# A change to a kernel

A Trainium2 kernel in raw Bass. Each change is traced through the code before it is run; then its result is given, and at the end why.

## The inputs

From the reference program:

~~~python
kernel_name = 'mk_conv_preact_d1_conv_nhwc256_5f45c2'
_drawn_inputs = setup_inputs
def setup_inputs(seed: int = 0):
    np.random.seed(seed)
    _w = jnp.asarray
    def _rec_inputs():
        import jax
        import jax.numpy as jnp
        _gk = jax.random.key(seed)
        x = -8.268e-05 + 0.9999 * jax.random.normal(jax.random.fold_in(_gk, 1), (16, 112, 112, 256), jnp.float32)
        return x
    x = _rec_inputs()
    def _L0_conv_setup():
        import jax, jax.numpy as jnp
        import numpy as np
        @jax.custom_vjp
        def ste_sign(x):
            return jnp.where(x >= 0, jnp.ones((), x.dtype), -jnp.ones((), x.dtype))
        def _ste_fwd(x):
            return (ste_sign(x), x)
        def _ste_bwd(x, g):
            return (g * (jnp.abs(x) <= 1).astype(g.dtype),)
        ste_sign.defvjp(_ste_fwd, _ste_bwd)
        key = jax.random.key(seed)
        k1, k2 = jax.random.split(key)
        x = jax.random.normal(k1, (16, 112, 112, 256), dtype=jnp.float32)
        kernel = jax.random.normal(k2, (3, 3, 256, 1), dtype=jnp.float32) * 0.1
        return {'x': x, 'kernel': kernel}
    _L0_conv_all = _L0_conv_setup()
    _L0_conv_in = {k: v for k, v in _L0_conv_all.items() if k in ('kernel', )}
    del _L0_conv_all
    return {
        "x": x,
        "L0_conv_kernel": _L0_conv_in["kernel"],
    }
def setup_inputs(seed=0):
    import zlib
    import numpy as np
    out = dict(_drawn_inputs(seed))
    spreads = {}
    factors = {}
    for name, (base, spread) in spreads.items():
        noise = np.random.default_rng([zlib.crc32(name.encode()), seed]).standard_normal(out[name].shape)
        drawn = base * np.exp(spread * noise) if base else spread * noise
        out[name] = jnp.asarray(drawn.astype(out[name].dtype))
    for name, factor in factors.items():
        out[name] = (out[name] * factor).astype(out[name].dtype)
    return out
~~~

## The kernel

This version passes the check below.

~~~python
from contextlib import ExitStack
import concourse.bass as bass
from concourse import mybir
F32 = mybir.dt.float32
FP8 = mybir.dt.float8e4
U8 = mybir.dt.uint8
U32 = mybir.dt.uint32
ALU = mybir.AluOpType
ACT = mybir.ActivationFunctionType
IMAGES, H, W, C = 16, 112, 112, 256
TAPS = 3
GC = 8
QC = 4
QUADS = GC // QC
HALVES = 2
HC = C // HALVES
GROUPS = HC // GC
SIDES = 2
SW = W // SIDES
CHUNKS = 4
CW = W // CHUNKS
PAIR = 2
PAIRS = GROUPS // PAIR
PC = PAIR * GC
HALF_STEPS = SIDES * PAIRS
STEPS = HALVES * HALF_STEPS
SUMS = SIDES * HALVES * GROUPS
MEANS = HALVES * PAIRS
LEAD = 2
SIGN_BUFS = 4
SIGN_BYTES = PC * (SW + 1)
CONV_BUFS = 3
MATS = TAPS * GC
FULL = 128
GROUP_BYTES = MATS * H + FULL - H
PERIOD = 4
FIRST = 1
def conv_preact(nc: bass.Bass, x: bass.AP, kern: bass.AP, out: bass.AP):
    kern_rows = kern.rearrange("a b c m -> a (b c m)")
    x_rows = x.rearrange("b h w c -> (b h) w c")
    out_rows = out.rearrange("b h w c -> (b h) w c")
    TC = TAPS * C
    with ExitStack() as ctx:
        def sb(name, shape, dt):
            return ctx.enter_context(nc.sbuf_tensor(name, shape, dt))
        def sem(name):
            return ctx.enter_context(nc.semaphore(name))
        pixels = sb("pixels", [FULL, SIDES, SW + 1, 3, HC], F32)
        bands = sb("bands", [H, GROUPS * GROUP_BYTES], FP8)
        pattern = sb("pattern", [H, C // GC, MATS, PERIOD], FP8)
        signs = sb("signs", [H, SIGN_BUFS, SIGN_BYTES], FP8)
        sums = sb("sums", [H, SIDES, HALVES, GROUPS], F32)
        means = sb("means", [H, HALVES, GROUPS], F32)
        unread = sb("unread", [H, 2, SW, GC], U8)
        averager = sb("averager", [H, H], F32)
        in_band = sb("in_band", [H, H], F32)
        mask = sb("mask", [H, H], U8)
        conv = [ctx.enter_context(nc.psum_tensor(f"conv{i}", [FULL, GC * FULL], F32))
                for i in range(CONV_BUFS)]
        averages = [ctx.enter_context(nc.psum_tensor(f"averages{q}", [H, 512], F32))
                    for q in range(2)]
        loaded = [sem(f"loaded{s}") for s in range(SIDES)]
        first_stored = [sem(f"first_stored{j}") for j in range(CHUNKS)]
        second_stored = [sem(f"second_stored{j}") for j in range(CHUNKS)]
        taps_cleared = sem("taps_cleared")
        taps_loaded = sem("taps_loaded")
        averager_ready = sem("averager_ready")
        mask_step = sem("mask_step")
        pads_ready = sem("pads_ready")
        pattern_step = sem("pattern_step")
        bands_ready = sem("bands_ready")
        edge_saved = sem("edge_saved")
        sums_ready = sem("sums_ready")
        averages_ready = sem("averages_ready")
        means_ready = sem("means_ready")
        signs_ready = sem("signs_ready")
        conv_ready = sem("conv_ready")
        added = sem("added")
        taps = bands[:, 0:PERIOD * TC * 4].bitcast(F32).rearrange("p (x j) -> p x j", x=PERIOD)
        band_words = bands[:, :].bitcast(U32).rearrange("p (g n) -> p g n", g=GROUPS)
        pattern_words = pattern[:, :, :, :].rearrange("p g m b -> p g (m b)").bitcast(U32)
        mask_words = mask[:, :].bitcast(U32)
        PW = PERIOD // 4
        def second(odd):
            return 0 if odd else 2
        def side_signs(s):
            return signs[:, s % SIGN_BUFS, :].rearrange("p (q w c) -> p q w c", q=PC // QC, c=QC)
        def columns(side):
            return slice(side, side + SW)
        def place(half, odd):
            return FIRST if half == 0 else second(odd)
        block = ctx.enter_context(nc.Block())
        @block.sync
        def _(sp):
            def chunk(j):
                side = j // 2
                return side, slice(side + j % 2 * CW, side + (j % 2 + 1) * CW)
            def load(i, j):
                rows = H
                side, cols = chunk(j)
                low = 0 if i % 2 else 1
                sp.dma_start(pixels[0:rows, side, cols, low:low + 2, :],
                             x_rows[i * H:i * H + rows, j * CW:(j + 1) * CW, :].rearrange(
                                 "r w (t c) -> r w t c", t=HALVES)).then_inc(loaded[side], 16)
            def store(i, j, at, half, stored):
                side, cols = chunk(j)
                sp.dma_start(out_rows[i * H:(i + 1) * H, j * CW:(j + 1) * CW,
                                      half * HC:(half + 1) * HC],
                             pixels[0:H, side, cols, at, :]).then_inc(stored[j], 16)
            def store_second(i):
                sp.wait_ge(added, STEPS * (i + 1))
                for j in range(CHUNKS):
                    store(i, j, second(i % 2), 1 - i % 2, second_stored)
            load(0, 0)
            sp.wait_ge(taps_cleared, 2)
            for r in range(PERIOD):
                rows = taps[r:H:PERIOD, :, :]
                for dh_hi, dh_lo in (((0, 0), (1, 2)) if r == PERIOD - 1 else
                                     ((0, 1), (2, 2)) if r == 0 else ((0, 2),)):
                    places = range((r + 1 - dh_lo) % PERIOD, (r + 1 - dh_hi) % PERIOD + 1)
                    src = kern_rows[dh_lo:(dh_hi - 1 if dh_hi else None):-1, :]
                    sp.dma_start(rows[:, places[0]:places[-1] + 1, :],
                                 src.unsqueeze(0).to_broadcast([H // PERIOD, len(places), TC])
                                 ).then_inc(taps_loaded, 16)
            for j in range(1, CHUNKS):
                load(0, j)
            for i in range(IMAGES):
                if i:
                    store_second(i - 1)
                for side in range(SIDES):
                    sp.wait_ge(added, STEPS * i + PAIRS * (side + 1))
                    here = range(side * 2, side * 2 + 2)
                    for j in here:
                        store(i, j, FIRST, i % 2, first_stored)
                    if i + 1 < IMAGES:
                        for j in here:
                            sp.wait_ge(first_stored[j], 16 * (i + 1))
                            if i:
                                sp.wait_ge(second_stored[j], 16 * i)
                            load(i + 1, j)
            store_second(IMAGES - 1)
            for j in range(CHUNKS):
                sp.wait_ge(first_stored[j], 16 * IMAGES)
                sp.wait_ge(second_stored[j], 16 * IMAGES)
        @block.gpsimd
        def _(pool):
            nc.gpsimd.memset(taps[:, 0:PERIOD // 2, :], 0.0).then_inc(taps_cleared, 1)
            nc.gpsimd.memset(averager[:, :], 1.0 / (H * W * GC)).then_inc(averager_ready, 1)
            nc.gpsimd.memset(in_band[:, :], 255.0).then_inc(mask_step, 1)
            pool.wait_ge(mask_step, 1)
            nc.gpsimd.affine_select(out=in_band[:, :], in_=in_band[:, :], compare_op=ALU.is_ge,
                                    fill=0.0, base=1, pattern=[[1, H]],
                                    channel_multiplier=-1).then_inc(mask_step, 1)
            pool.wait_ge(mask_step, 2)
            nc.gpsimd.affine_select(out=in_band[:, :], in_=in_band[:, :], compare_op=ALU.is_ge,
                                    fill=0.0, base=1, pattern=[[-1, H]],
                                    channel_multiplier=1).then_inc(mask_step, 1)
            pool.wait_ge(mask_step, 3)
            nc.gpsimd.tensor_copy(mask[:, :], in_band[:, :]).then_inc(mask_step, 1)
        @block.scalar
        def _(act):
            def side_sums(i, side, k, at, after_first):
                for g in range(GROUPS):
                    n = k * GROUPS + g
                    if after_first or n >= 2:
                        act.wait_ge(sums_ready, i * SUMS + n - 1)
                    nc.scalar.activation(unread[:, g % 2, :, :],
                                         pixels[0:H, side, columns(side), at,
                                                g * GC:(g + 1) * GC],
                                         ACT.Copy,
                                         accum_out=sums[:, side, k % HALVES, g:g + 1]
                                         ).then_inc(sums_ready, 1)
                    if side == SIDES - 1 and g % PAIR == PAIR - 1:
                        half, q = k % HALVES, g // PAIR
                        act.wait_ge(averages_ready, i * MEANS + half * PAIRS + q + 1)
                        nc.scalar.copy(means[:, half, q * PAIR:(q + 1) * PAIR],
                                       averages[q % 2][:, 0:PAIR]).then_inc(means_ready, 1)
            def image(i, odd, after_first=True):
                both = slice(0, 2) if odd else slice(1, 3)
                act.wait_ge(loaded[0], 16 * 2 * (i + 1))
                if after_first:
                    act.wait_ge(signs_ready, (i - 1) * STEPS + HALF_STEPS)
                nc.scalar.copy(pixels[0:H, 1, 0, both, :],
                               pixels[0:H, 0, SW - 1, both, :]).then_inc(edge_saved, 1)
                side_sums(i, 0, 0, FIRST, after_first)
                side_sums(i, 0, 1, second(odd), after_first)
                act.wait_ge(loaded[1], 16 * 2 * (i + 1))
                nc.scalar.copy(pixels[0:H, 0, SW, both, :],
                               pixels[0:H, 1, 1, both, :]).then_inc(edge_saved, 1)
                side_sums(i, 1, 2, FIRST, after_first)
                if after_first:
                    act.wait_ge(signs_ready, i * STEPS)
                side_sums(i, 1, 3, second(odd), after_first)
            image(0, False, after_first=False)
            image(1, True)
            with act.Fori(1, IMAGES // 2) as r:
                for odd in range(2):
                    image(r * 2 + odd, odd)
        @block.tensor
        def _(pe):
            pe.wait_ge(averager_ready, 1)
            pe.wait_ge(pads_ready, 1)
            def pair_averages(i, half, q):
                pe.wait_ge(sums_ready, i * SUMS + (HALVES + half) * GROUPS + PAIR * (q + 1))
                for side in range(SIDES):
                    average = nc.tensor.matmul(averages[q % 2][:, 0:PAIR], averager[:, :],
                                               sums[:, side, half, q * PAIR:(q + 1) * PAIR],
                                               start=side == 0, stop=side == SIDES - 1)
                average.then_inc(averages_ready, 1)
            def channel(sums_to, moving, g, c, side):
                for dw in (1, 0, 2):
                    at = g * GROUP_BYTES + (dw * GC + c) * H
                    lo = max(0, 1 - dw - side)
                    hi = min(SW, SW + 2 - dw - side)
                    off = dw - 1 + side
                    product = nc.tensor.matmul(sums_to[:, lo:hi], bands[:, at:at + FULL],
                                               moving[:, lo + off:hi + off],
                                               start=dw == 1, stop=dw == 2)
                return product
            def step(i, s, after_first):
                half, side, q = s // HALF_STEPS, s // PAIRS % SIDES, s % PAIRS
                if half and side == 0:
                    pe.wait_ge(bands_ready, GROUPS * (i + 1) + PAIR * (q + 1))
                elif s < PAIRS and not after_first:
                    pe.wait_ge(bands_ready, PAIR * (q + 1))
                pe.wait_ge(signs_ready, i * STEPS + s + 1)
                if s >= CONV_BUFS:
                    pe.wait_ge(added, i * STEPS + s + 1 - CONV_BUFS)
                elif after_first:
                    pe.wait_ge(added, i * STEPS)
                pe.nop(nofuse=True)
                sums_to = conv[s % CONV_BUFS][:, :].rearrange("p (c w) -> p c w", c=PC)
                for c in range(PC):
                    product = channel(sums_to[:, c, :], side_signs(s)[:, c // QC, :, c % QC],
                                      q * PAIR + c // GC, c % GC, side)
                product.then_inc(conv_ready, 1)
            def image(i, after_first=True):
                pair_averages(i, 0, 0)
                pair_averages(i, 0, 1)
                for s in range(STEPS):
                    step(i, s, after_first)
                    if s + 2 < PAIRS:
                        pair_averages(i, 0, s + 2)
                    elif PAIRS <= s < HALF_STEPS:
                        pair_averages(i, 1, s - PAIRS)
            image(0, after_first=False)
            image(1)
            with pe.Fori(1, IMAGES // 2) as r:
                for odd in range(2):
                    image(r * 2 + odd)
        @block.vector
        def _(dve):
            nc.vector.memset(taps[:, PERIOD // 2:, :], 0.0).then_inc(taps_cleared, 1)
            dve.wait_ge(taps_loaded, 16 * (PERIOD + 2))
            nc.vector.tensor_scalar(taps[:, :, :], taps[:, :, :], 0.0, 4.0,
                                    ALU.is_ge, ALU.mult).then_inc(pattern_step, 1)
            dve.wait_ge(pattern_step, 1)
            for dw in range(TAPS):
                nc.vector.tensor_scalar(
                    pattern[:, :, dw * GC:(dw + 1) * GC, :],
                    taps[:, :, dw * C:(dw + 1) * C].rearrange("p x (g c) -> p g c x", c=GC),
                    2.0, None, ALU.subtract, saturate=False).then_inc(pattern_step, 1)
            dve.wait_ge(pattern_step, 1 + TAPS)
            pads = band_words[:, :, MATS * H // 4:]
            nc.vector.memset(pads, 0).then_inc(pads_ready, 1)
            dve.wait_ge(mask_step, 4)
            def build(half, g):
                dst = band_words[:, g, 0:MATS * H // 4].rearrange("p (m a b) -> p m a b",
                                                                  m=MATS, b=PW)
                src = pattern_words[:, half * GROUPS + g, :].rearrange("p (m b) -> p m b", b=PW)
                src = src.unsqueeze(2).to_broadcast([H, MATS, H // PERIOD, PW])
                msk = mask_words.rearrange("p (a b) -> p a b", b=PW)
                msk = msk.unsqueeze(1).to_broadcast([H, MATS, H // PERIOD, PW])
                nc.vector.tensor_tensor(dst, msk, src, ALU.bitwise_and).then_inc(bands_ready, 1)
            def sign(i, s, odd):
                half, side, q = s // HALF_STEPS, s // PAIRS % SIDES, s % PAIRS
                if side == 0:
                    dve.wait_ge(means_ready, i * MEANS + half * PAIRS + q + 1)
                    dve.nop(nofuse=True)
                for k in range(PAIR):
                    g = q * PAIR + k
                    src = pixels[0:H, side, :, place(half, odd), g * GC:(g + 1) * GC]
                    compared = nc.vector.tensor_scalar(
                        side_signs(s)[:, k * QUADS:(k + 1) * QUADS, :, :],
                        src.rearrange("p w (q c) -> p q w c", c=QC),
                        means[:, half, g:g + 1], 0.5, ALU.is_ge, ALU.subtract, saturate=False)
                compared.then_inc(signs_ready, 1)
            def add(i, s, odd):
                half, side, q = s // HALF_STEPS, s // PAIRS % SIDES, s % PAIRS
                dve.wait_ge(conv_ready, i * STEPS + s + 1)
                here = pixels[0:H, side, columns(side), place(half, odd), q * PC:(q + 1) * PC]
                result = conv[s % CONV_BUFS][0:H, :].rearrange("p (c w) -> p w c", c=PC)
                nc.vector.tensor_tensor(here, here, result[:, 0:SW, :],
                                        ALU.add).then_inc(added, 1)
            def image(i, odd):
                dve.wait_ge(edge_saved, SIDES * (i + 1))
                for s in range(LEAD):
                    sign(i, s, odd)
                for s in range(STEPS):
                    if s + LEAD < STEPS:
                        sign(i, s + LEAD, odd)
                    ahead = s + 1 - HALF_STEPS
                    if s == HALF_STEPS:
                        for g in range(PAIR):
                            build(1 - odd, g)
                    if 0 < ahead < PAIRS:
                        for g in range(ahead * PAIR, (ahead + 1) * PAIR):
                            build(1 - odd, g)
                    add(i, s, odd)
            for g in range(GROUPS):
                build(0, g)
            for i in range(2):
                image(i, i)
            with dve.Fori(1, IMAGES // 2) as r:
                for odd in range(2):
                    image(r * 2 + odd, odd)
def kernel(x, L0_conv_kernel):
    import numpy as np
    import concourse.bacc as bacc
    from concourse.bass_utils import run_bass_kernel_spmd
    nc = bacc.Bacc("TRN2", target_bir_lowering=False, num_devices=1, dynamic_dma_scratch_size=1024)
    arrays = {"x_dram": np.ascontiguousarray(x), "kern_dram": np.ascontiguousarray(L0_conv_kernel)}
    ins = [nc.dram_tensor(n, a.shape, mybir.dt.from_np(a.dtype), kind="ExternalInput").ap()
           for n, a in arrays.items()]
    out = nc.dram_tensor("out_dram", x.shape, F32, kind="ExternalOutput").ap()
    conv_preact(nc, *ins, out)
    r = run_bass_kernel_spmd(nc, [arrays], core_ids=[0])
    return r.results[0]["out_dram"]
~~~

## The check

Each version is built for the chip and then run in the instruction-level simulator with its race detector on. The run must end, and the outputs must be finite and agree with the reference within bounds. A version can fail by a data race, a semaphore race, a deadlock, NaN or inf, wrong values, a read of memory that it has not written, or a refusal by the build. The simulator fills memory that was never written with NaN and refuses most reads of bytes that still belong to an earlier tile.

## Change 1, to the kernel above

~~~diff
--- before.py
+++ after.py
@@ -5,6 +5,7 @@
 FP8 = mybir.dt.float8e4
 U8 = mybir.dt.uint8
 U32 = mybir.dt.uint32
+I32 = mybir.dt.int32
 ALU = mybir.AluOpType
 ACT = mybir.ActivationFunctionType
 IMAGES, H, W, C = 16, 112, 112, 256
@@ -13,55 +14,56 @@
 QC = 4
 QUADS = GC // QC
 HALVES = 2
-HC = C // HALVES
-GROUPS = HC // GC
+GROUPS = C // GC
+HALF_GROUPS = GROUPS // HALVES
 SIDES = 2
 SW = W // SIDES
-CHUNKS = 4
-CW = W // CHUNKS
+SLOTS = 3
+PIECES = 8
+CW = SW // PIECES
+STORE_LEAD = 3
 PAIR = 2
 PAIRS = GROUPS // PAIR
+HALF_PAIRS = PAIRS // HALVES
 PC = PAIR * GC
-HALF_STEPS = SIDES * PAIRS
-STEPS = HALVES * HALF_STEPS
-SUMS = SIDES * HALVES * GROUPS
-MEANS = HALVES * PAIRS
+STEPS = SIDES * PAIRS
+SUMS = SIDES * GROUPS
 LEAD = 2
-SIGN_BUFS = 4
+SIGN_BUFS = 3
 SIGN_BYTES = PC * (SW + 1)
 CONV_BUFS = 3
 MATS = TAPS * GC
 FULL = 128
 GROUP_BYTES = MATS * H + FULL - H
-PERIOD = 4
-FIRST = 1
+PERIOD = 8
+ROUND = 3
 def conv_preact(nc: bass.Bass, x: bass.AP, kern: bass.AP, out: bass.AP):
     kern_rows = kern.rearrange("a b c m -> a (b c m)")
     x_rows = x.rearrange("b h w c -> (b h) w c")
     out_rows = out.rearrange("b h w c -> (b h) w c")
     TC = TAPS * C
+    LOAD_ROWS = FULL
     with ExitStack() as ctx:
         def sb(name, shape, dt):
             return ctx.enter_context(nc.sbuf_tensor(name, shape, dt))
         def sem(name):
             return ctx.enter_context(nc.semaphore(name))
-        pixels = sb("pixels", [FULL, SIDES, SW + 1, 3, HC], F32)
-        bands = sb("bands", [H, GROUPS * GROUP_BYTES], FP8)
-        pattern = sb("pattern", [H, C // GC, MATS, PERIOD], FP8)
+        slots = sb("slots", [FULL, SLOTS, SW + 1, C], F32)
+        bands = sb("bands", [H, HALF_GROUPS * GROUP_BYTES], FP8)
+        pattern = sb("pattern", [H, GROUPS, MATS, PERIOD], FP8)
         signs = sb("signs", [H, SIGN_BUFS, SIGN_BYTES], FP8)
-        sums = sb("sums", [H, SIDES, HALVES, GROUPS], F32)
-        means = sb("means", [H, HALVES, GROUPS], F32)
-        unread = sb("unread", [H, 2, SW, GC], U8)
-        averager = sb("averager", [H, H], F32)
-        in_band = sb("in_band", [H, H], F32)
-        mask = sb("mask", [H, H], U8)
+        sums = sb("sums", [H, SIDES, GROUPS], F32)
+        means = sb("means", [H, GROUPS], F32)
+        unread = sb("unread", [H, 2, 1, GC], U8)
+        averager = sb("averager", [H, 1], F32)
+        word_mask = sb("word_mask", [H, H // 4], I32)
         conv = [ctx.enter_context(nc.psum_tensor(f"conv{i}", [FULL, GC * FULL], F32))
                 for i in range(CONV_BUFS)]
-        averages = [ctx.enter_context(nc.psum_tensor(f"averages{q}", [H, 512], F32))
-                    for q in range(2)]
-        loaded = [sem(f"loaded{s}") for s in range(SIDES)]
-        first_stored = [sem(f"first_stored{j}") for j in range(CHUNKS)]
-        second_stored = [sem(f"second_stored{j}") for j in range(CHUNKS)]
+        averages = ctx.enter_context(nc.psum_tensor("averages", [H, 512], F32))
+        left_loaded = sem("left_loaded")
+        edge_loaded = sem("edge_loaded")
+        right_loaded = sem("right_loaded")
+        stored = [[sem(f"stored{s}_{k}") for k in range(PIECES)] for s in range(SIDES)]
         taps_cleared = sem("taps_cleared")
         taps_loaded = sem("taps_loaded")
         averager_ready = sem("averager_ready")
@@ -69,49 +71,62 @@
         pads_ready = sem("pads_ready")
         pattern_step = sem("pattern_step")
         bands_ready = sem("bands_ready")
-        edge_saved = sem("edge_saved")
+        edges_saved = sem("edges_saved")
         sums_ready = sem("sums_ready")
         averages_ready = sem("averages_ready")
         means_ready = sem("means_ready")
         signs_ready = sem("signs_ready")
         conv_ready = sem("conv_ready")
         added = sem("added")
-        taps = bands[:, 0:PERIOD * TC * 4].bitcast(F32).rearrange("p (x j) -> p x j", x=PERIOD)
-        band_words = bands[:, :].bitcast(U32).rearrange("p (g n) -> p g n", g=GROUPS)
-        pattern_words = pattern[:, :, :, :].rearrange("p g m b -> p g (m b)").bitcast(U32)
-        mask_words = mask[:, :].bitcast(U32)
+        TAP_BYTES = PERIOD * TC * 4
+        taps = bands[:, 0:TAP_BYTES].bitcast(F32).rearrange("p (x j) -> p x j", x=PERIOD)
+        spare_bytes = 4 * (H + H // 4 + PERIOD)
+        spare = bands[:, TAP_BYTES:TAP_BYTES + spare_bytes].bitcast(F32)
+        place_mask = bands[:, TAP_BYTES + spare_bytes:TAP_BYTES + spare_bytes + PERIOD].bitcast(U8)
+        in_band, in_word, in_place = (spare[:, 0:H], spare[:, H:H + H // 4],
+                                      spare[:, H + H // 4:])
+        band_words = bands[:, :].bitcast(U32).rearrange("p (g n) -> p g n", g=HALF_GROUPS)
+        band_ints = bands[:, :].bitcast(I32).rearrange("p (g n) -> p g n", g=HALF_GROUPS)
+        pattern_words = pattern[:, :, :, :].rearrange("p g m b -> p (g m b)").bitcast(U32)
+        pattern_ints = pattern[:, :, :, :].rearrange("p g m b -> p g (m b)").bitcast(I32)
         PW = PERIOD // 4
-        def second(odd):
-            return 0 if odd else 2
-        def side_signs(s):
-            return signs[:, s % SIGN_BUFS, :].rearrange("p (q w c) -> p q w c", q=PC // QC, c=QC)
+        def slot_of(image, side):
+            return (SIDES * image + side) % SLOTS
         def columns(side):
             return slice(side, side + SW)
-        def place(half, odd):
-            return FIRST if half == 0 else second(odd)
+        def step_of(s):
+            side, t = s // PAIRS, s % PAIRS
+            return side, (t + HALF_PAIRS * side) % PAIRS
+        def step_signs(s):
+            return signs[:, s % SIGN_BUFS, :].rearrange("p (q w c) -> p q w c", q=PC // QC, c=QC)
         block = ctx.enter_context(nc.Block())
         @block.sync
         def _(sp):
-            def chunk(j):
-                side = j // 2
-                return side, slice(side + j % 2 * CW, side + (j % 2 + 1) * CW)
-            def load(i, j):
-                rows = H
-                side, cols = chunk(j)
-                low = 0 if i % 2 else 1
-                sp.dma_start(pixels[0:rows, side, cols, low:low + 2, :],
-                             x_rows[i * H:i * H + rows, j * CW:(j + 1) * CW, :].rearrange(
-                                 "r w (t c) -> r w t c", t=HALVES)).then_inc(loaded[side], 16)
-            def store(i, j, at, half, stored):
-                side, cols = chunk(j)
-                sp.dma_start(out_rows[i * H:(i + 1) * H, j * CW:(j + 1) * CW,
-                                      half * HC:(half + 1) * HC],
-                             pixels[0:H, side, cols, at, :]).then_inc(stored[j], 16)
-            def store_second(i):
-                sp.wait_ge(added, STEPS * (i + 1))
-                for j in range(CHUNKS):
-                    store(i, j, second(i % 2), 1 - i % 2, second_stored)
-            load(0, 0)
+            def piece(side, k):
+                return (slice(side + k * CW, side + (k + 1) * CW),
+                        slice(side * SW + k * CW, side * SW + (k + 1) * CW))
+            def load(i, side, k):
+                rows = LOAD_ROWS if i < IMAGES - 1 else H
+                cols, at = piece(side, k)
+                landed = (left_loaded if side == 0 else edge_loaded if k == 0 else right_loaded)
+                sp.dma_start(slots[0:rows, slot_of(i, side), cols, :],
+                             x_rows[i * H:i * H + rows, at, :]).then_inc(landed, 16)
+            def store(i, side, k):
+                cols, at = piece(side, k)
+                sp.dma_start(out_rows[i * H:(i + 1) * H, at, :],
+                             slots[0:H, slot_of(i, side), cols, :]).then_inc(stored[side][k], 16)
+            def turn(i, side, ahead):
+                sp.wait_ge(added, STEPS * i + PAIRS * (side + 1))
+                for k in range(PIECES + STORE_LEAD):
+                    if k < PIECES:
+                        store(i, side, k)
+                    n = k - STORE_LEAD
+                    if n >= 0 and ahead < IMAGES:
+                        sp.wait_ge(stored[side][n], 16 * (i + 1))
+                        if side == 0 and n + 1 < PIECES:
+                            sp.wait_ge(stored[side][n + 1], 16 * (i + 1))
+                        load(ahead, 1 - side, n)
+            load(0, 0, 0)
             sp.wait_ge(taps_cleared, 2)
             for r in range(PERIOD):
                 rows = taps[r:H:PERIOD, :, :]
@@ -122,89 +137,110 @@
                     sp.dma_start(rows[:, places[0]:places[-1] + 1, :],
                                  src.unsqueeze(0).to_broadcast([H // PERIOD, len(places), TC])
                                  ).then_inc(taps_loaded, 16)
-            for j in range(1, CHUNKS):
-                load(0, j)
+            for i, side in ((0, 0), (0, 1), (1, 0)):
+                for k in range(1 if (i, side) == (0, 0) else 0, PIECES):
+                    load(i, side, k)
             for i in range(IMAGES):
-                if i:
-                    store_second(i - 1)
-                for side in range(SIDES):
-                    sp.wait_ge(added, STEPS * i + PAIRS * (side + 1))
-                    here = range(side * 2, side * 2 + 2)
-                    for j in here:
-                        store(i, j, FIRST, i % 2, first_stored)
-                    if i + 1 < IMAGES:
-                        for j in here:
-                            sp.wait_ge(first_stored[j], 16 * (i + 1))
-                            if i:
-                                sp.wait_ge(second_stored[j], 16 * i)
-                            load(i + 1, j)
-            store_second(IMAGES - 1)
-            for j in range(CHUNKS):
-                sp.wait_ge(first_stored[j], 16 * IMAGES)
-                sp.wait_ge(second_stored[j], 16 * IMAGES)
+                turn(i, 0, i + 1)
+                turn(i, 1, i + 2)
+            for side in range(SIDES):
+                for k in range(PIECES):
+                    sp.wait_ge(stored[side][k], 16 * IMAGES)
         @block.gpsimd
         def _(pool):
             nc.gpsimd.memset(taps[:, 0:PERIOD // 2, :], 0.0).then_inc(taps_cleared, 1)
             nc.gpsimd.memset(averager[:, :], 1.0 / (H * W * GC)).then_inc(averager_ready, 1)
-            nc.gpsimd.memset(in_band[:, :], 255.0).then_inc(mask_step, 1)
+            nc.gpsimd.memset(in_band, 255.0)
+            nc.gpsimd.memset(in_word, 1.0).then_inc(mask_step, 1)
             pool.wait_ge(mask_step, 1)
-            nc.gpsimd.affine_select(out=in_band[:, :], in_=in_band[:, :], compare_op=ALU.is_ge,
-                                    fill=0.0, base=1, pattern=[[1, H]],
+            nc.gpsimd.affine_select(out=in_band, in_=in_band, compare_op=ALU.is_ge,
+                                    fill=0.0, base=1, pattern=[[1, H]], channel_multiplier=-1)
+            nc.gpsimd.affine_select(out=in_word, in_=in_word, compare_op=ALU.is_ge,
+                                    fill=0.0, base=4, pattern=[[4, H // 4]],
                                     channel_multiplier=-1).then_inc(mask_step, 1)
             pool.wait_ge(mask_step, 2)
-            nc.gpsimd.affine_select(out=in_band[:, :], in_=in_band[:, :], compare_op=ALU.is_ge,
-                                    fill=0.0, base=1, pattern=[[-1, H]],
+            nc.gpsimd.affine_select(out=in_band, in_=in_band, compare_op=ALU.is_ge,
+                                    fill=0.0, base=1, pattern=[[-1, H]], channel_multiplier=1)
+            nc.gpsimd.affine_select(out=in_word, in_=in_word, compare_op=ALU.is_ge,
+                                    fill=0.0, base=1, pattern=[[-4, H // 4]],
                                     channel_multiplier=1).then_inc(mask_step, 1)
             pool.wait_ge(mask_step, 3)
-            nc.gpsimd.tensor_copy(mask[:, :], in_band[:, :]).then_inc(mask_step, 1)
+            nc.gpsimd.tensor_copy(word_mask[:, :], in_word).then_inc(mask_step, 1)
+            pool.wait_ge(mask_step, 4)
+            pool.wait_ge(pattern_step, 5 + TAPS)
+            def build(g):
+                dst = band_ints[:, g % HALF_GROUPS, 0:MATS * H // 4].rearrange(
+                    "p (m a b) -> p m a b", m=MATS, b=PW)
+                src = pattern_ints[:, g, :].rearrange("p (m b) -> p m b", b=PW)
+                src = src.unsqueeze(2).to_broadcast([H, MATS, H // PERIOD, PW])
+                msk = word_mask[:, :].rearrange("p (a b) -> p a b", b=PW)
+                msk = msk.unsqueeze(1).to_broadcast([H, MATS, H // PERIOD, PW])
+                nc.gpsimd.tensor_tensor(dst, src, msk, ALU.mult).then_inc(bands_ready, 1)
+            def image(i):
+                for side in range(SIDES):
+                    for t in range(HALF_PAIRS):
+                        pool.wait_ge(conv_ready, i * STEPS + side * PAIRS + t + 1)
+                        for k in range(PAIR):
+                            build((1 - side) * HALF_GROUPS + t * PAIR + k)
+            for g in range(HALF_GROUPS):
+                build(g)
+            image(0)
+            with pool.Fori(0, (IMAGES - 1) // ROUND) as r:
+                for j in range(ROUND):
+                    image(r * ROUND + j + 1)
         @block.scalar
         def _(act):
-            def side_sums(i, side, k, at, after_first):
+            def side_sums(i, j, side, after_first):
+                def save_means(q):
+                    act.wait_ge(averages_ready, i * PAIRS + q + 1)
+                    nc.scalar.copy(means[:, q * PAIR:(q + 1) * PAIR],
+                                   averages[:, q % 2 * PAIR:(q % 2 + 1) * PAIR]
+                                   ).then_inc(means_ready, 1)
                 for g in range(GROUPS):
-                    n = k * GROUPS + g
+                    n = side * GROUPS + g
                     if after_first or n >= 2:
                         act.wait_ge(sums_ready, i * SUMS + n - 1)
-                    nc.scalar.activation(unread[:, g % 2, :, :],
-                                         pixels[0:H, side, columns(side), at,
-                                                g * GC:(g + 1) * GC],
-                                         ACT.Copy,
-                                         accum_out=sums[:, side, k % HALVES, g:g + 1]
+                    nc.scalar.activation(unread[:, g % 2, :, :].to_broadcast([H, SW, GC]),
+                                         slots[0:H, slot_of(j, side), columns(side),
+                                               g * GC:(g + 1) * GC],
+                                         ACT.Copy, accum_out=sums[:, side, g:g + 1]
                                          ).then_inc(sums_ready, 1)
-                    if side == SIDES - 1 and g % PAIR == PAIR - 1:
-                        half, q = k % HALVES, g // PAIR
-                        act.wait_ge(averages_ready, i * MEANS + half * PAIRS + q + 1)
-                        nc.scalar.copy(means[:, half, q * PAIR:(q + 1) * PAIR],
-                                       averages[q % 2][:, 0:PAIR]).then_inc(means_ready, 1)
-            def image(i, odd, after_first=True):
-                both = slice(0, 2) if odd else slice(1, 3)
-                act.wait_ge(loaded[0], 16 * 2 * (i + 1))
-                if after_first:
-                    act.wait_ge(signs_ready, (i - 1) * STEPS + HALF_STEPS)
-                nc.scalar.copy(pixels[0:H, 1, 0, both, :],
-                               pixels[0:H, 0, SW - 1, both, :]).then_inc(edge_saved, 1)
-                side_sums(i, 0, 0, FIRST, after_first)
-                side_sums(i, 0, 1, second(odd), after_first)
-                act.wait_ge(loaded[1], 16 * 2 * (i + 1))
-                nc.scalar.copy(pixels[0:H, 0, SW, both, :],
-                               pixels[0:H, 1, 1, both, :]).then_inc(edge_saved, 1)
-                side_sums(i, 1, 2, FIRST, after_first)
+                    if side == 1 and g % PAIR == PAIR - 1:
+                        q = g // PAIR
+                        if q == 0:
+                            save_means(0)
+                        elif q > 1:
+                            save_means(q - 1)
+                if side == 1:
+                    save_means(PAIRS - 1)
+            def image(i, j, after_first=True):
+                act.wait_ge(left_loaded, 16 * PIECES * (i + 1))
+                side_sums(i, j, 0, after_first)
+                act.wait_ge(edge_loaded, 16 * (i + 1))
+                left, right = slot_of(j, 0), slot_of(j, 1)
+                nc.scalar.copy(slots[0:H, right, 0, :], slots[0:H, left, SW - 1, :])
+                nc.scalar.copy(slots[0:H, left, SW, :], slots[0:H, right, 1, :]
+                               ).then_inc(edges_saved, 1)
+                act.wait_ge(right_loaded, 16 * (PIECES - 1) * (i + 1))
                 if after_first:
                     act.wait_ge(signs_ready, i * STEPS)
-                side_sums(i, 1, 3, second(odd), after_first)
-            image(0, False, after_first=False)
-            image(1, True)
-            with act.Fori(1, IMAGES // 2) as r:
-                for odd in range(2):
-                    image(r * 2 + odd, odd)
+                side_sums(i, j, 1, after_first)
+            image(0, 0, after_first=False)
+            with act.Fori(0, (IMAGES - 1) // ROUND) as r:
+                for j in range(ROUND):
+                    image(r * ROUND + j + 1, (j + 1) % ROUND)
         @block.tensor
         def _(pe):
             pe.wait_ge(averager_ready, 1)
             pe.wait_ge(pads_ready, 1)
-            def pair_averages(i, half, q):
-                pe.wait_ge(sums_ready, i * SUMS + (HALVES + half) * GROUPS + PAIR * (q + 1))
+            def pair_averages(i, q):
+                pe.wait_ge(sums_ready, i * SUMS + GROUPS + PAIR * (q + 1))
+                if q >= 2:
+                    pe.wait_ge(means_ready, i * PAIRS + q - 1)
                 for side in range(SIDES):
-                    average = nc.tensor.matmul(averages[q % 2][:, 0:PAIR], averager[:, :],
-                                               sums[:, side, half, q * PAIR:(q + 1) * PAIR],
+                    average = nc.tensor.matmul(averages[:, q % 2 * PAIR:(q % 2 + 1) * PAIR],
+                                               averager[:, :].to_broadcast([H, H]),
+                                               sums[:, side, q * PAIR:(q + 1) * PAIR],
                                                start=side == 0, stop=side == SIDES - 1)
                 average.then_inc(averages_ready, 1)
             def channel(sums_to, moving, g, c, side):
@@ -218,10 +254,12 @@
                                                start=dw == 1, stop=dw == 2)
                 return product
             def step(i, s, after_first):
-                half, side, q = s // HALF_STEPS, s // PAIRS % SIDES, s % PAIRS
-                if half and side == 0:
-                    pe.wait_ge(bands_ready, GROUPS * (i + 1) + PAIR * (q + 1))
-                elif s < PAIRS and not after_first:
+                side, q = step_of(s)
+                built = HALF_GROUPS * (SIDES * i + 1)
+                if s % PAIRS >= HALF_PAIRS:
+                    pe.wait_ge(bands_ready, built + HALF_GROUPS * side
+                               + PAIR * (q % HALF_PAIRS + 1))
+                elif s < HALF_PAIRS and not after_first:
                     pe.wait_ge(bands_ready, PAIR * (q + 1))
                 pe.wait_ge(signs_ready, i * STEPS + s + 1)
                 if s >= CONV_BUFS:
@@ -231,89 +269,78 @@
                 pe.nop(nofuse=True)
                 sums_to = conv[s % CONV_BUFS][:, :].rearrange("p (c w) -> p c w", c=PC)
                 for c in range(PC):
-                    product = channel(sums_to[:, c, :], side_signs(s)[:, c // QC, :, c % QC],
-                                      q * PAIR + c // GC, c % GC, side)
+                    product = channel(sums_to[:, c, :], step_signs(s)[:, c // QC, :, c % QC],
+                                      q % HALF_PAIRS * PAIR + c // GC, c % GC, side)
                 product.then_inc(conv_ready, 1)
             def image(i, after_first=True):
-                pair_averages(i, 0, 0)
-                pair_averages(i, 0, 1)
+                pair_averages(i, 0)
+                pair_averages(i, 1)
                 for s in range(STEPS):
                     step(i, s, after_first)
                     if s + 2 < PAIRS:
-                        pair_averages(i, 0, s + 2)
-                    elif PAIRS <= s < HALF_STEPS:
-                        pair_averages(i, 1, s - PAIRS)
+                        pair_averages(i, s + 2)
             image(0, after_first=False)
-            image(1)
-            with pe.Fori(1, IMAGES // 2) as r:
-                for odd in range(2):
-                    image(r * 2 + odd)
+            with pe.Fori(0, (IMAGES - 1) // ROUND) as r:
+                for j in range(ROUND):
+                    image(r * ROUND + j + 1)
         @block.vector
         def _(dve):
             nc.vector.memset(taps[:, PERIOD // 2:, :], 0.0).then_inc(taps_cleared, 1)
             dve.wait_ge(taps_loaded, 16 * (PERIOD + 2))
             nc.vector.tensor_scalar(taps[:, :, :], taps[:, :, :], 0.0, 4.0,
                                     ALU.is_ge, ALU.mult).then_inc(pattern_step, 1)
-            dve.wait_ge(pattern_step, 1)
+            dve.wait_ge(mask_step, 3)
+            nc.vector.tensor_reduce(in_place, in_band.rearrange("p (a x) -> p x a", x=PERIOD),
+                                    mybir.AxisListType.X, ALU.add).then_inc(pattern_step, 1)
+            dve.wait_ge(pattern_step, 2)
+            nc.vector.tensor_copy(place_mask[:, :], in_place).then_inc(pattern_step, 1)
             for dw in range(TAPS):
                 nc.vector.tensor_scalar(
                     pattern[:, :, dw * GC:(dw + 1) * GC, :],
                     taps[:, :, dw * C:(dw + 1) * C].rearrange("p x (g c) -> p g c x", c=GC),
                     2.0, None, ALU.subtract, saturate=False).then_inc(pattern_step, 1)
-            dve.wait_ge(pattern_step, 1 + TAPS)
+            dve.wait_ge(pattern_step, 3 + TAPS)
+            words = pattern_words.rearrange("p (n b) -> p n b", b=PW)
+            places = place_mask[:, :].bitcast(U32).unsqueeze(1).to_broadcast(
+                [H, GROUPS * MATS, PW])
+            nc.vector.tensor_tensor(words, places, words, ALU.bitwise_and).then_inc(pattern_step, 1)
             pads = band_words[:, :, MATS * H // 4:]
+            dve.wait_ge(mask_step, 4)
             nc.vector.memset(pads, 0).then_inc(pads_ready, 1)
-            dve.wait_ge(mask_step, 4)
-            def build(half, g):
-                dst = band_words[:, g, 0:MATS * H // 4].rearrange("p (m a b) -> p m a b",
-                                                                  m=MATS, b=PW)
-                src = pattern_words[:, half * GROUPS + g, :].rearrange("p (m b) -> p m b", b=PW)
-                src = src.unsqueeze(2).to_broadcast([H, MATS, H // PERIOD, PW])
-                msk = mask_words.rearrange("p (a b) -> p a b", b=PW)
-                msk = msk.unsqueeze(1).to_broadcast([H, MATS, H // PERIOD, PW])
-                nc.vector.tensor_tensor(dst, msk, src, ALU.bitwise_and).then_inc(bands_ready, 1)
-            def sign(i, s, odd):
-                half, side, q = s // HALF_STEPS, s // PAIRS % SIDES, s % PAIRS
+            dve.wait_ge(pads_ready, 1)
+            dve.nop(nofuse=True).then_inc(pattern_step, 1)
+            def sign(i, j, s):
+                side, q = step_of(s)
                 if side == 0:
-                    dve.wait_ge(means_ready, i * MEANS + half * PAIRS + q + 1)
+                    dve.wait_ge(means_ready, i * PAIRS + q + 1)
                     dve.nop(nofuse=True)
                 for k in range(PAIR):
                     g = q * PAIR + k
-                    src = pixels[0:H, side, :, place(half, odd), g * GC:(g + 1) * GC]
+                    src = slots[0:H, slot_of(j, side), :, g * GC:(g + 1) * GC]
                     compared = nc.vector.tensor_scalar(
-                        side_signs(s)[:, k * QUADS:(k + 1) * QUADS, :, :],
+                        step_signs(s)[:, k * QUADS:(k + 1) * QUADS, :, :],
                         src.rearrange("p w (q c) -> p q w c", c=QC),
-                        means[:, half, g:g + 1], 0.5, ALU.is_ge, ALU.subtract, saturate=False)
+                        means[:, g:g + 1], 0.5, ALU.is_ge, ALU.subtract, saturate=False)
                 compared.then_inc(signs_ready, 1)
-            def add(i, s, odd):
-                half, side, q = s // HALF_STEPS, s // PAIRS % SIDES, s % PAIRS
+            def add(i, j, s):
+                side, q = step_of(s)
                 dve.wait_ge(conv_ready, i * STEPS + s + 1)
-                here = pixels[0:H, side, columns(side), place(half, odd), q * PC:(q + 1) * PC]
+                here = slots[0:H, slot_of(j, side), columns(side), q * PC:(q + 1) * PC]
                 result = conv[s % CONV_BUFS][0:H, :].rearrange("p (c w) -> p w c", c=PC)
                 nc.vector.tensor_tensor(here, here, result[:, 0:SW, :],
                                         ALU.add).then_inc(added, 1)
-            def image(i, odd):
-                dve.wait_ge(edge_saved, SIDES * (i + 1))
+            def image(i, j):
+                dve.wait_ge(edges_saved, i + 1)
                 for s in range(LEAD):
-                    sign(i, s, odd)
+                    sign(i, j, s)
                 for s in range(STEPS):
                     if s + LEAD < STEPS:
-                        sign(i, s + LEAD, odd)
-                    ahead = s + 1 - HALF_STEPS
-                    if s == HALF_STEPS:
-                        for g in range(PAIR):
-                            build(1 - odd, g)
-                    if 0 < ahead < PAIRS:
-                        for g in range(ahead * PAIR, (ahead + 1) * PAIR):
-                            build(1 - odd, g)
-                    add(i, s, odd)
-            for g in range(GROUPS):
-                build(0, g)
-            for i in range(2):
-                image(i, i)
-            with dve.Fori(1, IMAGES // 2) as r:
-                for odd in range(2):
-                    image(r * 2 + odd, odd)
+                        sign(i, j, s + LEAD)
+                    add(i, j, s)
+            image(0, 0)
+            with dve.Fori(0, (IMAGES - 1) // ROUND) as r:
+                for j in range(ROUND):
+                    image(r * ROUND + j + 1, (j + 1) % ROUND)
 def kernel(x, L0_conv_kernel):
     import numpy as np
     import concourse.bacc as bacc
~~~

### Trace

1. Hunks in order.
- Constants: GROUPS=32, HALF_GROUPS=16, SLOTS=3, PIECES=8, CW=7, PAIRS=16, STEPS=32, SUMS=64, SIGN_BUFS=3, PERIOD=8, ROUND=3.
- Buffers: `slots` replaces `pixels`; `bands` holds 16 groups; the mask scratch moves into `bands`; `averager` is [H,1]; `unread` is one pixel wide; one `averages` bank replaces two. Load semaphores become `left_loaded`, `edge_loaded`, `right_loaded`, with `stored[side][k]` for stores.
- Sync: `turn` stores one half and loads another half into its slot; three halves are loaded up front.
- Gpsimd: masks, then `build` by int32 multiply, interleaved with `conv_ready`.
- Scalar: sums per side, `save_means` one pair late, edge copies under `edges_saved`.
- Tensor: `pair_averages` into one bank, new `bands_ready` targets.
- Vector: place mask, masked pattern, sign and add over `slots`.

2. SBUF space. slots 3\*57\*256\*4 = 175104; bands 16\*2704 = 43264; pattern 6144; signs 2736; sums 256; means 128; unread 16; averager 4; word_mask 112. The total is 227764 bytes. 224 KiB less the kernel's 1024 bytes of scratch is 228352, so at most 588 bytes remain. Small padding fits. The prior code held 227376.

3. Mask scratch. Taps take 24576 bytes, the scratch 592, `place_mask` 8, ending at 25176 inside group 9, whose pads begin at 27024. `pattern_step` counts: compare 1, reduce 2, copy 3, three subtractions 4 to 6, AND 7, nop 8. Pool waits for `5 + TAPS` = 8, which needs the AND and, through `pads_ready`, the pads memset. Scratch reads are finished before `build` overwrites them. Pool's `in_band` steps precede the `in_word` steps that carry the increments, on the same partitions and cores.

4. Is the multiply exact? The Trainium skill's GPSIMD page promises exact integers only for add and says the ordinary path is fp32. Pattern bytes are 0x40 or 0xC0 for +2 and -2, and the place mask leaves at most three adjacent bytes in a period of eight. Within one word the bits in use span at most 18 (6 to 23, or 14 to 31), which fits the fp32 significand. Times 0 or 1 it is exact. Row p=8: places 7,0,1; words 1 and 2 are selected (4\*b-8+4>=0 and 9-4\*b>=0), giving columns 7,8,9. Rows 0 and 111 lose the missing neighbour. The suspicion closes.

5. Bands reuse. Image i starts with `bands_ready` = 16+32i. After side 0 step t, Pool builds groups 16+2t and 17+2t into slots 2t and 2t+1; step 8+t waits 16(2i+1)+2(t+1). Side 1 uses q=8..15 first, and low groups return after each step; its steps 8..15 wait 16 more. For i=0, s=8 the target is 18, at i=15, s=31 it is 528, the total built. The last matrix reads bytes 2576 to 2704, including zeroed pads.

6. Slots. `turn(i,0,i+1)` stores slot 2i%3 and loads (i+1,1), the same slot. `turn(i,1,i+2)` stores slot (2i+1)%3 and loads (i+2,0), the same one. Load n for side 1 covers columns 1+7n to 7+7n, overlapping stores n and n+1, and both are waited. The reverse shift overlaps stores n and n-1, the latter waited one trip earlier. The 128-row load ends at row 1696 of 1792 for i=14. The edge copy into column 0 follows `edge_loaded`, itself behind the store of piece 0.

7. Signs and means. Sign s+2 reuses the buffer of s-1, whose convolution DVE waited for in add(s-1). Sign(s+2) needs pair s+2, issued after step s, which needs sign s, add s-3 and, where it waits for `bands_ready`, the builds of step 5. No cycle is found. `act.wait_ge(signs_ready, i * STEPS)` protects means from the previous image's readers.

8. Load semaphores: can a different set of increments meet the wait? SP runs `for i, side in ((0, 0), (0, 1), (1, 0))` with `load(i, side, k)` and no wait between the halves. For side 0, `landed` is `left_loaded` for both images. Eight loads of (0,0) bring 128, eight of (1,0) another 128. ACT for image 0 executes `act.wait_ge(left_loaded, 16 * PIECES * (i + 1))`, the target 128. With seven pieces of (0,0) complete and one of (1,0) complete, the count is 128, and piece 7 of slot 0 may be absent. Partial increments mix as well.

9. Does queue order rule this out? All come from SP, but the Trainium skill's DMA page says completion is not FIFO per issuing engine and that two in-flight DMAs sharing a semaphore can satisfy a wait before the first has landed. The other 128 increments are issued with no dependence on ACT's wait. Nothing printed closes the question.

10. A middle trip: `turn(i, 1, i + 2)` waits `added` = 32(i+1), all of image i. It then loads (i+2,0) on `left_loaded`. ACT's wait for (i+1,0), 128(i+2), is in its image i+1 code, which those adds do not imply. By those adds alone the same ambiguity would recur. The old code loaded image i+1 only after adds that implied ACT's wait on image i, so this is new. `right_loaded` and `edge_loaded` keep that property: loads of (i+1,1) follow side 0 adds, which need means computed after both waits.

11. Consequence: `side_sums(i, j, 0, after_first)` then reads `slots[0:H, 0, 0:56, ...]`, possibly before piece 7 lands. That is the data race behind the semaphore race.

12. Averages bank. At q=2 ACT issues activation g=5, then `save_means(1)`, reading columns 2:4. PE's pair 2 waits sums g=5 and `means_ready` 16i+1, then writes columns 0:2 of the same bank. Step 0 between them needs only means 1. Copy 1 and matmul 2 are formally unordered; a full step lies before the matmul, so a real overlap is less likely. This is a second, later fault if banks are compared by order.

13. Weighing. The wait on `left_loaded` at 128 is ACT's first action, and increments of image 1's loads can meet it on the first trip. The bank overlap comes later and depends on how banks are treated. Masks, builds, slots and space hold. The forecast is a semaphore race on `left_loaded`; a pass would need same-queue DMA completions taken as ordered.

Verdict before the run: it fails with a semaphore race (chance of passing: 32 in 100).

### Result

The version was refused by the build.

~~~text
AssertionError: Activation output 0 (unread): the access pattern [[16, 112], [0, 56], [1, 8]] ([step, count] pairs, steps in elements) names some elements more than once. No semaphore wait can go between two writes of one instruction, and bass does not define which of them stays (an accumulating DMA loses additions). Name each element once, or split the instruction into several, each waiting for the one before to complete.
  line 191, in conv_preact: @block.scalar
  line 228, in _: image(0, 0, after_first=False)
  line 218, in image: side_sums(i, j, 0, after_first)
  line 203, in side_sums: nc.scalar.activation(unread[:, g % 2, :, :].to_broadcast([H, SW, GC]),
~~~

## Trying a fix

The message rejects the scalar activation's output `unread`. Its pattern is 112 partitions, then step 0 with count 56, then step 1 with count 8. So `SW` = 56 pixel positions write the same `GC` = 8 bytes, and no wait can go between two writes of one instruction. Change 1 shrank `unread` to `[H, 2, 1, GC]` and added `.to_broadcast([H, SW, GC])` on the output; the other printed broadcasts are inputs, which may repeat. A repair needs 56 * 8 = 448 distinct elements. Two byte buffers add 880 bytes where step 2 leaves at most 588. PSUM has room: three `conv` tensors take six banks and `averages` one, so the eighth holds 448 fp32 elements in 1792 of its 2048 bytes. With one buffer instead of two, activation n must wait until activation n - 1 has completed, so the count becomes `i * SUMS + n`.

~~~diff
--- before.py
+++ after.py
@@ -55,5 +55,5 @@
         sums = sb("sums", [H, SIDES, GROUPS], F32)
         means = sb("means", [H, GROUPS], F32)
-        unread = sb("unread", [H, 2, 1, GC], U8)
+        unread = ctx.enter_context(nc.psum_tensor("unread", [H, 512], F32))
         averager = sb("averager", [H, 1], F32)
         word_mask = sb("word_mask", [H, H // 4], I32)
@@ -199,7 +199,7 @@
                 for g in range(GROUPS):
                     n = side * GROUPS + g
-                    if after_first or n >= 2:
-                        act.wait_ge(sums_ready, i * SUMS + n - 1)
-                    nc.scalar.activation(unread[:, g % 2, :, :].to_broadcast([H, SW, GC]),
+                    if after_first or n >= 1:
+                        act.wait_ge(sums_ready, i * SUMS + n)
+                    nc.scalar.activation(unread[:, 0:SW * GC].rearrange("p (w c) -> p w c", c=GC),
                                          slots[0:H, slot_of(j, side), columns(side),
                                                g * GC:(g + 1) * GC],
~~~

Each output element is now named once, and every activation waits for the one before, so the single buffer has no unordered rewrite. The eighth PSUM bank has no other user, and SBUF use falls by 16 bytes. The risk lies in what the refusal hid: the `left_loaded` count of step 8, where image 1's loads can raise the count that image 0 waits for, and the shared `averages` bank of step 12. The first is more likely than not to be reported. Chance of passing: 35 in 100.

The patched version failed with a semaphore race.

~~~text
SemaphoreRace: Activation (I-1304) waits for semaphore $100 left_loaded >= 128, which can be met by SP (I-52) (incremented it to 16), SP (I-64) (incremented it to 32), SP (I-65) (incremented it to 48), SP (I-66) (incremented it to 64), SP (I-67) (incremented it to 80), SP (I-68) (incremented it to 96), SP (I-69) (incremented it to 112), SP (I-70) (incremented it to 128) and also by SP (I-79) (incremented it to 144), SP (I-80) (incremented it to 160), SP (I-81) (incremented it to 176), SP (I-82) (incremented it to 192), SP (I-83) (incremented it to 208), SP (I-84) (incremented it to 224), SP (I-85) (incremented it to 240), SP (I-86) (incremented it to 256): on hardware the wait may pass after either.
~~~

### A second try, on top of the first

The refused output is gone, and the semaphore race it hid now shows. It is the fault of steps 8 and 9. Activation waits for `left_loaded` >= 128. The increments to 128 are the eight loads of (0, 0), and those to 256 are the loads of (1, 0), issued with no wait between. In `turn(i, 1, i + 2)` the adds prove image i, not the landing of (i + 1, 0). The uncounted increments must follow the counted ones, so SP should wait for 16 * `PIECES` before loading (1, 0), and for 16 * `PIECES` * (i + 2) before the first load of (i + 2, 0). This needs no extra semaphore. Step 12's second fault is mended too: copy q - 1 may read the `averages` bank while matmul q writes it, so pair q waits for q copies.

~~~diff
--- before.py
+++ after.py
@@ -126,4 +126,6 @@
                         if side == 0 and n + 1 < PIECES:
                             sp.wait_ge(stored[side][n + 1], 16 * (i + 1))
+                        if side == 1 and n == 0:
+                            sp.wait_ge(left_loaded, 16 * PIECES * (i + 2))
                         load(ahead, 1 - side, n)
             load(0, 0, 0)
@@ -139,4 +141,6 @@
                                  ).then_inc(taps_loaded, 16)
             for i, side in ((0, 0), (0, 1), (1, 0)):
+                if i:
+                    sp.wait_ge(left_loaded, 16 * PIECES)
                 for k in range(1 if (i, side) == (0, 0) else 0, PIECES):
                     load(i, side, k)
@@ -236,6 +240,6 @@
             def pair_averages(i, q):
                 pe.wait_ge(sums_ready, i * SUMS + GROUPS + PAIR * (q + 1))
-                if q >= 2:
-                    pe.wait_ge(means_ready, i * PAIRS + q - 1)
+                if q >= 1:
+                    pe.wait_ge(means_ready, i * PAIRS + q)
                 for side in range(SIDES):
                     average = nc.tensor.matmul(averages[:, q % 2 * PAIR:(q % 2 + 1) * PAIR],
~~~

Every load that raises `left_loaded` past a target is now issued after that target is met. Each new SP wait counts only loads already issued: 128 before (1, 0), then 256 in `turn(0, 1, 2)`, so it cannot block for good. The `means_ready` wait adds no cycle, since `save_means(q - 1)` needs only the matmul of pair q - 1. The risk left is an unseen fault in the values or in the final SBUF layout, since the run stopped at the race. Chance of passing: 77 in 100.

The patched version passed the check.

The run confirms that the rewritten `unread` output and the added waits pass together; the patched version was not run on a chip. It cures the refused write and the `left_loaded` race. It gives up the second scratch buffer, the overlap of the loads of (0, 0) with those of (1, 0), and the overlap of a mean's copy with the next pair's matmul. The `means_ready` edit was never tested alone, so its need is not proven by a run. The second try states the fault for every pair, but it begins at pair 2: `save_means(0)` is issued before the activations of g = 2 and 3, whose sums pair 1 already waits for.

## Why change 1 failed

The rule comes from the message: an instruction's output pattern may name each element only once. It is checked while the kernel is built, and that the values are never read does not excuse the pattern. Before the change, the `[H, 2, SW, GC]` scratch held 448 distinct elements per parity.

The second fault has its own rule. Where a `>=` wait counts DMA increments, an increment that it did not count is safe only when it is ordered after the wait or after the increments that the wait counted. The loads of (1, 0) were ordered after neither. The SP wait supplies the second of these orders.

On a chip. The build refuses this version, so no program exists and nothing reaches a chip.

The trace in hindsight. Step 1 recorded that "`unread` is one pixel wide", and step 2 counted its 16 bytes. No later step examined the activation's output; step 11 followed only the `slots` input of `side_sums`. The shape `[H, 2, 1, GC]` beside `.to_broadcast([H, SW, GC])` on an output showed the zero step.

Steps 8 and 9 found a real fault, and the first try's run reported it once the build was past the refusal. As a forecast for change 1 itself, step 13 missed, because the refusal precedes any run.

Step 12's missing order between ACT's copy and the next matmul in the `averages` bank is also real by bank. The first try's run stopped at `left_loaded`, and the patched version already held the wait for it, so no run shows whether the checker would report it. The totals of steps 2 and 5 hold.

To carry over. When a change gives an instruction a new output pattern, write out its [step, count] pairs: a pattern that names an element more than once, as a step of 0 with a count above 1 does, is refused by the builder even if nothing reads the result.
